# A change to a kernel

A Trainium2 kernel in raw Bass. Each change is traced through the code before it is run; then its result is given, and at the end why.

## The inputs

From the reference program:

~~~python
kernel_name = 'mk_seq_preln_d1_jaxref_r4_1ec1fd'
~~~

The reference program's inputs, by name, type and shape:

~~~text
L0_attn_u: float32 [2, 4096, 256]
L0_attn_W_in: float32 [4640, 256]
L0_attn_conv_w: float32 [4352, 4]
L0_attn_conv_b: float32 [4352]
L0_attn_z_bias: float32 [256]
L0_attn_D: float32 [32]
L0_attn_W_out: float32 [256, 256]
L0_ffn_weight: float32 [256, 256]
L0_ffn_bias: float32 [256]
L0_ffn_delta_w: float32 [256, 8]
L0_ffn_delta_act: float32 [1]
~~~

## The kernel

This version passes the check below. Parts that the changes do not touch are left out, as marked.

~~~python
from contextlib import ExitStack
import concourse.bass as bass
from concourse import mybir
ALU = mybir.AluOpType
ACT = mybir.ActivationFunctionType
F32, F16, BF16, I32 = mybir.dt.float32, mybir.dt.float16, mybir.dt.bfloat16, mybir.dt.int32
AX = mybir.AxisListType
P = 128
D = 256
KT = D // P
NH = 32
HD = D // NH
NS = 64
T = 512
Q = 64
NC = T // Q
NSUB = T // P
NP = NH // 2
TAPS = 4
HALO = 4
QUART = NH // 2 // NSUB
HT = T // 2
HX = P + HALO
QB = 32
NQB = D // QB
EPS = 1e-5
TINY = 1e-30
U_SCALE = 1024.0
W_EXP = 13
EXPONENT = 0x7F800000
MAGIC = 1.5 * 2.0 ** 22
LN2 = 0.6931471805599453
CH_B, CH_C, CH_Z, CH_A = D, D + NH * NS, D + 2 * NH * NS, 2 * D + 2 * NH * NS
PARTS = [(0, 0), (0, 1), (1, 0)]
class Steps:
    def __init__(self, sem, names, lead=0):
        self.sem, self.names, self.lead = sem, names.split(), lead
    def after(self, name, turn):
        return (turn + self.lead) * len(self.names) + self.names.index(name) + 1
    def turns(self, n):
        return (n + self.lead) * len(self.names)
class Dmas:
    def __init__(self, sem):
        self.sem = sem
    def done(self, n):
        return n * 16 + 16
def build(nc, u, w_in, conv_w, conv_b, z_bias, d_skip, w_out, f_w, f_b, f_dw, f_da, constf, constb, out):
    NB, L, _ = u.shape
    BPB = L // T
    NBLK = NB * BPB
    NG = NBLK * NP
    u_v = u.rearrange("b (n p) d -> (b n) p d", p=P)
    out_v = out.rearrange("b (n p) d -> (b n) p d", p=P)
    with ExitStack() as ctx:
        def sb(name, shape, dt=F32):
            return ctx.enter_context(nc.sbuf_tensor(name, shape, dt))
        def sem(name):
            return ctx.enter_context(nc.semaphore(name))
        wpair_d = nc.dram_tensor("wpair_d", [NP + 2, P, 2 * KT * 2 * P], F16).ap()
        par_d = nc.dram_tensor("par_d", [NP + 2, P, 10], F32).ap()
        cs_d = nc.dram_tensor("cs_d", [NBLK, NH, 3, T], BF16).ap()
        ecs_d = nc.dram_tensor("ecs_d", [NBLK, NH, T], F32).ap()
        y_d = nc.dram_tensor("y_d", [NG, P, 2 * Q], F32).ap()
        CF = sb("CF", [P, constf.shape[1]])
        CB = sb("CB", [P, 768], BF16)
# ... lines 66 to 73 left out
        WX = sb("WX", [P, 2, KT, 2, P], F16)
        WZ = sb("WZ", [P, 2, KT, 2, P], F16)
        WA = sb("WA", [P, 2, KT, 2, P], F16)
        PX = sb("PX", [P, 2, 5])
        UZ = sb("UZ", [P, 2])
        UA = sb("UA", [P, 2])
        ZB = sb("ZB", [P, 2])
        DSK = sb("DSK", [P, 2])
        WOT = sb("WOT", [P, 2, D])
        WQT = sb("WQT", [P, KT, 3, D], BF16)
        FBP = sb("FBP", [3, D], BF16)
        UT = [sb(f"UT{e}", [P, KT, 2, HALO + T], F16) for e in range(2)]
        X = [sb(f"X{e}", [P, NSUB, D]) for e in range(2)]
        WDT = [sb(f"WDT{e}", [P, NSUB, NH]) for e in range(2)]
        XS = [sb(f"XS{e}", [P, 2, T]) for e in range(2)]
        GZ = [sb(f"GZ{e}", [P, 2, T]) for e in range(2)]
        D0 = sb("D0", [P, 2 * NP, HD, NC + 1])
        SST = sb("SST", [P, NP, HD])
        POW = sb("POW", [P, 1])
        LNA = [sb("UA_in", [P, D]), sb("XN", [P, D]), sb("STA", [P, 6]), sb("MVA", [P, 2]),
               sb("VEA", [P, 1]), sb("RSTDA", [P, 1])]
        XT = sb("XT", [P, 2, P])
        ZT = sb("ZT", [P, 2, 2, P])
        AB = sb("AB", [NH, 8, P])
        CSP = sb("CSP", [NH, 3, P], BF16)
        DM = sb("DM", [NH, NP, 2])
        UC = sb("UC", [P, D])
        YL = sb("YL", [P, 2, 2, 2, Q])
        ECS = sb("ECS", [P, 2, P])
        GT = sb("GT", [P, 2, P])
        LNC = [sb("XR", [P, D]), sb("XNC", [P, D]), sb("STC", [P, 6]), sb("MVC", [P, 2]),
               sb("VEC", [P, 1]), sb("RSTDC", [P, 1])]
        QX = sb("QX", [P, 2 * D])
        QM = sb("QM", [P, 2 * D])
        QE = sb("QE", [P, 3, 2 * NQB])
        XQ = sb("XQ", [P, D], BF16)
        XQT = sb("XQT", [P, KT, P], BF16)
        OUT = sb("OUT", [P, D])
        WP = [sb(f"WP{e}", [P, 2, KT, 2, P], F16) for e in range(2)]
        PAR = [sb(f"PAR{e}", [P, 2, 5]) for e in range(2)]
        ROWS = [sb(f"ROWS{e}", [12, T], BF16) for e in range(2)]
        ROWM = [sb(f"ROWM{e}", [12, NSUB, 2, Q], BF16) for e in range(2)]
        BC = [sb(f"BC{e}", [P, 2, T]) for e in range(2)]
        XD = [sb(f"XD{e}", [P, NSUB, 80]) for e in range(2)]
        XW = [sb(f"XW{e}", [P, NSUB, 32]) for e in range(2)]
        YSB = [sb(f"YSB{e}", [P, 2 * Q]) for e in range(2)]
        BTK = sb("BTK", [P, NSUB, P])
        TAP = [sb(f"TAP{tile}", [P, T]) for tile in range(2)]
        LM = sb("LM", [P, T])
        MM = sb("MM", [P, T])
        DAT = sb("DAT", [P, HD, NC + 1])
        SC = sb("SC", [P, HD, NC + 1])
        SP = [sb(f"SP{e}", [P, NSUB, 96]) for e in range(2)]
        WR = sb("WR", [P, 2, D])
        CWR = sb("CWR", [P, 2, 5])
        WS = sb("WS", [P, 4, 2])
        WHL = sb("WHL", [P, 2, KT, 2, P], F16)
        WPAR = sb("WPAR", [P, 2, 5])
        WO = sb("WO", [P, 2, D])
        FW = sb("FW", [P, 2 * D])
        FDW = sb("FDW", [P, 2, NQB])
        FDA = sb("FDA", [P, 1])
        FS = sb("FS", [P, 3, 2 * NQB + 1])
        FB = sb("FB", [1, D])
        FBS = sb("FBS", [1, 3, D], BF16)
        FBR = sb("FBR", [1, 2, D])
        ps = [ctx.enter_context(nc.psum_tensor(f"ps{i}", [P, 2, 512], F32)) for i in range(4)]
        psB, psC = ps[0], ps[1]
# ... lines 142 to 153 left out
        ld_u, ld_uc = sem("ld_u"), sem("ld_uc")
        st_w, st_cs, st_out = Dmas(sem("st_w")), Dmas(sem("st_cs")), Dmas(sem("st_out"))
# ... lines 156 to 159 left out
        WP_DMAS, ROW_DMAS, Y_DMAS, CS_DMAS = 2, 3, 6, 2
        zeroed = sem("zeroed")
        w_dve = Steps(sem("w_dve"), "max floor expo scale undo scaled high low cw par", lead=1)
        w_pe = Steps(sem("w_pe"), "transposed")
        o_dve = Steps(sem("o_dve"), "wout amax floor expo inv inv2 step xs clip bits clamp up q wq wq2 wq3 "
                                    "p1 r1 p2 r2 p3 b1 s1 b2 s2 b3")
        o_act = Steps(sem("o_act"), "tanh down up")
        o_pe = Steps(sem("o_pe"), "wout wq")
        h_dve = Steps(sem("h_dve"), "halo")
        a_dve = Steps(sem("a_dve"), "stats aggr eps norm ut_low x20 x10 x00 x21 x11 x01 "
                                    "relu dt cs tail p1 r1 p2 r2 p3 dm d0", lead=1)
        a_act = Steps(sem("a_act"), "ut_high x30 x31 abs z0 z1 ez lz sig e ln wd ecs x_tok wdt", lead=1)
        a_pe = Steps(sem("a_pe"), "ut x a z x_tok wdt d0", lead=1)
        a_pool = Steps(sem("a_pool"), "rstd xs gate", lead=1)
        f_pe = Steps(sem("f_pe"), "b c", lead=2)
        f_act = Steps(sem("f_act"), "b3 b c3 c", lead=2)
        f_dve = Steps(sem("f_dve"), "b1 b c1 c", lead=2)
        f_pool = Steps(sem("f_pool"), "b xd xw c", lead=2)
        b_pe = Steps(sem("b_pe"), "b_tok n scores0 decay scores", lead=2)
        y_pe = Steps(sem("y_pe"), "y", lead=2)
        b_act = Steps(sem("b_act"), "b_tok l", lead=2)
        y_act = Steps(sem("y_act"), "y", lead=2)
        b_dve = Steps(sem("b_dve"), "carry dat scan sp save m", lead=2)
# ... lines 183 to 186 left out
        c_pool = Steps(sem("c_pool"), "yo yd yx gate rstd", lead=1)
        blk = ctx.enter_context(nc.Block())
        WTURNS = NP + 3
        N_CONST = 2 + 1 + 2 + 5 + 4
        def at(i):
            return bass.ds(i, 1)
        def run_blocks(engine, quarter, last, start=None):
            def begin(b, p):
                if start is not None:
                    start(b, p)
            begin(1, 1)
            quarter(0, 0, 0, True, False, True)
            with engine.Fori(1, NSUB) as i:
                quarter(0, i, 0, True, False, False)
            with engine.Fori(0, (NBLK - 2) // 2) as k:
                begin(k * 2 + 2, 0)
                with engine.Fori(0, NSUB) as i:
                    quarter(k * 2 + 1, i, 1, True, True, False)
                begin(k * 2 + 3, 1)
                with engine.Fori(0, NSUB) as i:
                    quarter(k * 2 + 2, i, 0, True, True, False)
            with engine.Fori(0, NSUB) as i:
                quarter(NBLK - 1, i, 1, False, True, False)
            last()
        @blk.sync
        def _(sync):
# ... lines 213 to 232 left out
            def load_rows(base0, base1, turn):
                sync.wait_ge(w_dve.sem, w_dve.turns(turn))
                for tile, rows in enumerate((base0, base1)):
                    sync.dma_start(WR[:, tile, :], w_in[rows]).then_inc(ld_w, 16)
            def load_conv(base0, base1):
                for tile, rows in enumerate((base0, base1)):
                    sync.dma_start(CWR[:, tile, 0:4], conv_w[rows]).then_inc(ld_w, 16)
                    sync.dma_start(CWR[:, tile, 4:5],
                                   conv_b[rows].rearrange("(p a) -> p a", a=1)).then_inc(ld_w, 16)
# ... lines 242 to 255 left out
            for i in range(3):
                sync.dma_start(FBP[i:i + 1, :], FBS[:, i, :]).then_inc(ld_fb, 16)
            sync.wait_ge(st_w.sem, st_w.done(NP * 2))
            sync.dma_start(wpair_d[NP:NP + 2], wpair_d[0:2]).then_inc(st_w.sem, 16)
            sync.dma_start(par_d[NP:NP + 2], par_d[0:2]).then_inc(st_w.sem, 16)
            sync.wait_ge(st_w.sem, st_w.done(NP * 2 + 2))
            def load_weights(e, s, g):
                sync.wait_ge(f_pe.sem, f_pe.after("c", g - 2))
                sync.dma_start(WP[e][:, :, :, :, :].rearrange("p t k a m -> p (t k a m)"),
                               wpair_d[s]).then_inc(ld_wp[e], 16)
                sync.wait_ge(f_dve.sem, f_dve.after("c", g - 2))
                sync.dma_start(PAR[e][:, :, :].rearrange("p a b -> p (a b)"), par_d[s]).then_inc(ld_wp[e], 16)
            def load_rows_of(e, g):
                sync.wait_ge(b_pe.sem, b_pe.after("decay", g - 2))
                rows = cs_d.rearrange("n h a t -> (n h) a t")[bass.ds(g * 2, 2)]
                sync.dma_start(ROWS[e][6:12, :], rows.rearrange("h a t -> (h a) t")).then_inc(ld_rows[e], 16)
                for half in range(2):
                    sync.dma_start(ROWM[e][half * 3:half * 3 + 3, :, :, :],
                                   rows.rearrange("h a (s c l) -> c a s h l", s=NSUB, c=2)[half]
                                   ).then_inc(ld_rows[e], 16)
            def store_y(e, g):
                sync.wait_ge(y_act.sem, y_act.after("y", g))
                sync.dma_start(y_d[g], YSB[e][:, :]).then_inc(st_y[e].sem, 16)
            def load_a(t):
                sync.wait_ge(a_dve.sem, a_dve.after("norm", t - 1))
                sync.dma_start(LNA[0][:, :], u_v[t % (NBLK * NSUB)]).then_inc(ld_u, 16)
            def store_sums(b, i, t):
                cols = bass.ds(i * P, P)
                sync.wait_ge(a_dve.sem, a_dve.after("p3", t))
                sync.dma_start(cs_d[b][:, :, cols], CSP[:, :, :]).then_inc(st_cs.sem, 16)
                sync.wait_ge(a_act.sem, a_act.after("ecs", t))
                sync.dma_start(ecs_d[b][:, cols], AB[:, 6, :]).then_inc(st_cs.sem, 16)
            def load_c(b, i, t):
                for e in range(2):
                    sync.wait_ge(st_y[e].sem, st_y[e].done(b * (NP // 2) + NP // 2))
                sync.wait_ge(c_pool.sem, c_pool.after("gate", t - 1))
                for ct in range(2):
                    pairs = y_d[bass.ds(b * NP + ct * (NP // 2), NP // 2)].rearrange("g (s c q) x -> s c g q x", s=NSUB, c=2)
# ... lines 294 to 298 left out
                sync.wait_ge(c_dve.sem, c_dve.after("res", t - 1))
                sync.dma_start(UC[:, :], u_v[t]).then_inc(ld_uc, 16)
            def store_c(t):
                sync.wait_ge(c_dve.sem, c_dve.after("out", t))
                sync.dma_start(out_v[t], OUT[:, :]).then_inc(st_out.sem, 16)
            def quarter(b, i, p, a, c, first):
                t, j, g = b * NSUB + i, i * QUART, b * NP + i * QUART
                for s in range(QUART):
                    e = s % 2
                    if s == 0:
                        sync.wait_ge(st_cs.sem, st_cs.done((b + 1) * (NSUB * CS_DMAS)))
                    load_rows_of(e, g + s)
                    if s == 1 and a:
# ... lines 312 to 327 left out
            def last():
                store_y(0, NG - 2)
                store_y(1, NG - 1)
# ... lines 331 to 334 left out
            for e in range(2):
                sync.wait_ge(ld_wp[e], (NG // 2 + 1) * (WP_DMAS * 16))
            sync.wait_ge(st_out.sem, st_out.done(NBLK * NSUB))
        def norm_stats(dve, steps, turn, buffers):
            src, _, st, mv, ve, _ = buffers
            nc.vector.bn_stats(st[:, :], src[:, :]).then_inc(steps.sem, 1)
            dve.wait_ge(steps.sem, steps.after("stats", turn))
            nc.vector.memset(ve[:, :], EPS)
            nc.vector.bn_aggr(mv[:, :], st[:, :]).then_inc(steps.sem, 1)
            dve.wait_ge(steps.sem, steps.after("aggr", turn))
            nc.vector.tensor_tensor(ve[:, :], ve[:, :], mv[:, 1:2], ALU.add).then_inc(steps.sem, 1)
        def norm_apply(dve, steps, turn, buffers, root):
            src, dst, _, mv, _, rstd = buffers
            dve.wait_ge(root.sem, root.after("rstd", turn))
            nc.vector.tensor_scalar(dst[:, :], src[:, :], mv[:, 0:1], rstd[:, :], ALU.subtract, ALU.mult
                                    ).then_inc(steps.sem, 1)
        def quantise(dve, steps, turn, src, n, down):
            def then(ins, name):
                ins.then_inc(steps.sem, 1)
                dve.wait_ge(steps.sem, steps.after(name, turn))
            q, m = QX[:, 0:n * QB], QM[:, 0:n * QB]
            e, inv, step = QE[:, 0, 0:n], QE[:, 1, 0:n], QE[:, 2, 0:n]
            def blocks(ap):
                return ap.rearrange("p (n q) -> p n q", q=QB)
# ... lines 359 to 375 left out
        def conv_taps(dve, steps, turn, tap, par, dst, names):
            for k, name in zip(reversed(range(len(names))), names):
                nc.vector.scalar_tensor_tensor(dst, tap(k), par[:, k:k + 1], dst,
                                               ALU.mult, ALU.add).then_inc(steps.sem, 1)
                if k:
                    dve.wait_ge(steps.sem, steps.after(name, turn))
        def halves(ap):
            return ap.rearrange("p (h t) -> p h t", h=2)
        def pair_tap(ps_tile):
            return lambda k: ps_tile[:, :, k + 1:k + 1 + HT]
        def x_tap(ct):
            return lambda k: psX[:, ct * HX + k + 1:ct * HX + k + 1 + P]
        @blk.vector
        def _(dve):
# ... lines 390 to 397 left out
            def prepare(turn, loads, dst, undo, par):
                def then(ins, name):
                    ins.then_inc(w_dve.sem, 1)
                    dve.wait_ge(w_dve.sem, w_dve.after(name, turn))
                dve.wait_ge(ld_w, loads)
# ... lines 403 to 423 left out
            with dve.Fori(0, NP) as j:
                dve.wait_ge(st_w.sem, st_w.done(j * 2))
                prepare(j, j * 96 + 96, WHL, WS[:, 2, :], WPAR)
            prepare(NP, NP * 96 + 96, WX, WS[:, 2, :], PX)
            prepare(NP + 1, NP * 96 + 96 + 32, WZ, UZ[:, :], None)
            prepare(NP + 2, NP * 96 + 96 + 48, WA, UA[:, :], None)
            def then(ins, name):
                ins.then_inc(o_dve.sem, 1)
                dve.wait_ge(o_dve.sem, o_dve.after(name, 0))
            dve.wait_ge(ld_const, N_CONST * 16)
# ... lines 434 to 446 left out
            then(v.tensor_copy(WQT[:, :, 0, :], t), "p1")
            then(v.tensor_tensor(r, t, WQT[:, :, 0, :], ALU.subtract), "r1")
            then(v.tensor_copy(WQT[:, :, 1, :], r), "p2")
            then(v.tensor_tensor(r, r, WQT[:, :, 1, :], ALU.subtract), "r2")
            then(v.tensor_copy(WQT[:, :, 2, :], r), "p3")
# ... lines 452 to 459 left out
            def conv_b(e, g):
                dve.wait_ge(f_pool.sem, f_pool.after("b", g))
                conv_taps(dve, f_dve, g, pair_tap(psB), PAR[e][:, 0, :], halves(BC[e][:, 0, :]), ("b1", "b"))
            def conv_c(e, g):
                dve.wait_ge(f_pool.sem, f_pool.after("c", g))
                conv_taps(dve, f_dve, g, pair_tap(psC), PAR[e][:, 1, :], halves(BC[e][:, 1, :]), ("c1", "c"))
            def back(e, slot, d_slot, g):
                def after(name):
                    dve.wait_ge(b_dve.sem, b_dve.after(name, g))
                v.tensor_scalar(DAT[:, :, 0], SST[:, slot, :], keep[:, at(g)], None, ALU.mult).then_inc(b_dve.sem, 1)
                dve.wait_ge(b_pe.sem, b_pe.after("n", g))
                for h in range(2):
# ... lines 472 to 489 left out
            def halo(b, p):
                dve.wait_ge(a_dve.sem, a_dve.after("ut_low", b * NSUB - 1))
                dve.wait_ge(f_pe.sem, f_pe.after("c", b * NP - NP - 1))
                v.tensor_scalar(UT[p][:, :, :, 0:HALO], UT[1 - p][:, :, :, T:T + HALO], keep[:, at(b * NP)], None,
                                ALU.mult).then_inc(h_dve.sem, 1)
            def a_then(t):
                def then(ins, name):
                    ins.then_inc(a_dve.sem, 1)
                    dve.wait_ge(a_dve.sem, a_dve.after(name, t))
                return then
            def a_stats(t):
                dve.wait_ge(ld_u, t * 16 + 16)
                norm_stats(dve, a_dve, t, LNA)
            def a_low(p, i, t):
                dve.wait_ge(a_pe.sem, a_pe.after("ut", t))
                dve.wait_ge(a_act.sem, a_act.after("ut_high", t))
                cols = bass.ds(i * P + HALO, P)
                v.scalar_tensor_tensor(UT[p][:, :, 1, cols], psU.rearrange("p (k t) -> p k t", k=KT), U_SCALE,
                                       UT[p][:, :, 0, cols], ALU.mult, ALU.subtract).then_inc(a_dve.sem, 1)
            def a_conv(t):
                dve.wait_ge(a_act.sem, a_act.after("abs", t))
                for ct in range(2):
                    conv_taps(dve, a_dve, t, x_tap(ct), PX[:, ct, :], XT[:, ct, :],
                              (f"x2{ct}", f"x1{ct}", f"x0{ct}"))
            def a_sums(t):
                then = a_then(t)
                dve.wait_ge(a_pe.sem, a_pe.after("a", t))
                dve.wait_ge(a_act.sem, a_act.after("ln", t))
                then(v.tensor_scalar(AB[:, 0, :], psA, UA[0:NH, 0:1], 0.0, ALU.mult, ALU.max), "relu")
                then(v.scalar_tensor_tensor(AB[:, 4, :], AB[:, 0, :], -1.0, AB[:, 3, :],
                                            ALU.mult, ALU.subtract), "dt")
                then(v.tensor_tensor_scan(AB[:, 5, :], csreset, AB[:, 4, :], 0.0, ALU.mult, ALU.add), "cs")
                cs = AB[:, 5, :].rearrange("h (c l) -> h c l", l=Q)
                v.tensor_tensor(AB[:, 7, :].rearrange("h (c l) -> h c l", l=Q),
                                cs[:, :, Q - 1:Q].broadcast_to([NH, 2, Q]), cs,
                                ALU.subtract).then_inc(a_dve.sem, 1)
                dve.wait_ge(st_cs.sem, st_cs.done(t * CS_DMAS))
                then(v.tensor_copy(CSP[:, 0, :], AB[:, 5, :]), "p1")
                then(v.tensor_tensor(AB[:, 2, :], AB[:, 5, :], CSP[:, 0, :], ALU.subtract), "r1")
                then(v.tensor_copy(CSP[:, 1, :], AB[:, 2, :]), "p2")
                then(v.tensor_tensor(AB[:, 3, :], AB[:, 2, :], CSP[:, 1, :], ALU.subtract), "r2")
                v.tensor_copy(CSP[:, 2, :], AB[:, 3, :]).then_inc(a_dve.sem, 1)
            def a_chunks(t):
                dve.wait_ge(a_act.sem, a_act.after("ecs", t))
                ends = AB[:, 6, :].rearrange("h (a c l) -> h a c l", a=1, l=Q)[:, :, :, Q - 1]
                v.tensor_tensor(DM[:, :, :], ends.broadcast_to([NH, NP, 2]),
                                maskj.unsqueeze(2).broadcast_to([NH, NP, 2]), ALU.mult
                                ).then_inc(a_dve.sem, 1)
            def a_d0(p, i, t):
                dve.wait_ge(a_pe.sem, a_pe.after("d0", t))
                d = psD0.rearrange("n (j a c) -> n j a c", a=1, c=2)
                chunks = bass.ds(i * 2 + 1, 2)
# ... lines 542 to 546 left out
                else:
                    i = v.tensor_scalar(D0[:, 1:NP + 1, :, chunks], d.broadcast_to([P, NP, HD, 2]),
                                        1.0, None, ALU.mult)
                i.then_inc(a_dve.sem, 1)
            def c_res(t):
                dve.wait_ge(ld_uc, t * 16 + 16)
                dve.wait_ge(c_pe.sem, c_pe.after("proj", t))
                v.tensor_tensor(LNC[0][:, :], psO, UC[:, :], ALU.add).then_inc(c_dve.sem, 1)
                dve.wait_ge(c_dve.sem, c_dve.after("res", t))
                norm_stats(dve, c_dve, t, LNC)
            def c_quant(t):
                norm_apply(dve, c_dve, t, LNC, c_pool)
                dve.wait_ge(c_dve.sem, c_dve.after("norm", t))
                quantise(dve, c_dve, t, LNC[1][:, :], NQB, FS[:, 2, 2 * NQB:2 * NQB + 1])
                v.tensor_tensor(XQ[:, :].rearrange("p (n q) -> p n q", q=QB),
                                QX[:, 0:D].rearrange("p (n q) -> p n q", q=QB),
                                QE[:, 2, 0:NQB].unsqueeze(2).broadcast_to([P, NQB, QB]), ALU.mult
                                ).then_inc(c_dve.sem, 1)
            def c_out(t):
                dve.wait_ge(c_pe.sem, c_pe.after("ffn", t))
                dve.wait_ge(st_out.sem, st_out.done(t))
                v.tensor_tensor(OUT[:, :], psO, LNC[0][:, :], ALU.add).then_inc(c_dve.sem, 1)
            def quarter(b, i, p, a, c, first):
# ... lines 570 to 612 left out
        def _(pool):
            g_ = nc.gpsimd
            pool.wait_ge(ld_const, N_CONST * 16)
            g_.memset(POW[:], -0.5).then_inc(zeroed, 1)
            pool.sem_inc(f_pool.sem, f_pool.turns(0))
            pool.sem_inc(a_pool.sem, a_pool.turns(0))
            pool.sem_inc(c_pool.sem, c_pool.turns(0))
            def add_tap(e, tile, g):
                name = "bc"[tile]
                pool.wait_ge(f_act.sem, f_act.after(name, g))
                g_.tensor_tensor(BC[e][:, tile, :], BC[e][:, tile, :], TAP[tile][:, :], ALU.add
                                 ).then_inc(f_pool.sem, 1)
            def operands(e, p, j, g):
                pool.wait_ge(y_pe.sem, y_pe.after("y", g - 2))
                for half in range(2):
                    rows = slice(half * Q, (half + 1) * Q)
                    xd = XD[e][rows, :, :].rearrange("p s (h x) -> p s h x", h=2)
                    i = g_.tensor_copy(xd[:, :, :, half * 16:half * 16 + HD],
                                       X[p][rows, :, bass.ds(j * 16, 16)].rearrange("p s (h q) -> p s h q", q=HD))
                i.then_inc(f_pool.sem, 1)
                for half in range(2):
                    rows = slice(half * Q, (half + 1) * Q)
                    i = g_.tensor_tensor(
                        XW[e][rows, :, half * 16:half * 16 + 16].rearrange("p s (h q) -> p s h q", q=HD),
                        X[p][rows, :, bass.ds(j * 16, 16)].rearrange("p s (h q) -> p s h q", q=HD),
                        WDT[p][rows, :, bass.ds(j * 2, 2)].unsqueeze(3).broadcast_to([Q, NSUB, 2, HD]), ALU.mult)
                i.then_inc(f_pool.sem, 1)
            def root(waits, dst, steps, t):
                pool.wait_ge(waits.sem, waits.after("eps", t))
                g_.tensor_tensor(dst[5][:, :], dst[4][:, :], POW[:, :], ALU.pow).then_inc(steps.sem, 1)
            def a_gate(p, i, t):
                cols = bass.ds(i * P, P)
                pool.wait_ge(a_dve.sem, a_dve.after("x01", t))
                g_.tensor_tensor(XS[p][:, :, cols], XT[:, :, :], DSK[:, :].unsqueeze(2).broadcast_to([P, 2, P]),
                                 ALU.mult).then_inc(a_pool.sem, 1)
                pool.wait_ge(a_act.sem, a_act.after("sig", t))
                g_.tensor_tensor(GZ[p][:, :, cols], ZT[:, 0, :, :], ZT[:, 1, :, :], ALU.mult
                                 ).then_inc(a_pool.sem, 1)
            def c_gate(p, i, t):
                def then(ins, name):
                    ins.then_inc(c_pool.sem, 1)
                    pool.wait_ge(c_pool.sem, c_pool.after(name, t))
                y = GT[:, :, :].rearrange("p a (c l) -> p (a c) l", l=Q)
                yl = YL[:, :, :, :, :].rearrange("p a c w l -> p (a c) w l")
                cols = bass.ds(i * P, P)
                pool.wait_ge(ld_y, (t + 1) * (Y_DMAS * 16))
                pool.wait_ge(c_pe.sem, c_pe.after("proj", t - 1))
                then(g_.tensor_tensor(y, yl[:, :, 1, :], ECS[:, :, :].rearrange("p a (c l) -> p (a c) l", l=Q),
                                      ALU.mult), "yo")
                then(g_.tensor_tensor(y, y, yl[:, :, 0, :], ALU.add), "yd")
                then(g_.tensor_tensor(GT[:, :, :], GT[:, :, :], XS[p][:, :, cols], ALU.add), "yx")
                g_.tensor_tensor(GT[:, :, :], GT[:, :, :], GZ[p][:, :, cols], ALU.mult
                                 ).then_inc(c_pool.sem, 1)
            def quarter(b, i, p, a, c, first):
                t, j, g = b * NSUB + i, i * QUART, b * NP + i * QUART
                ta, tc = t + NSUB, t - NSUB
                for s in range(QUART):
                    if s == 0:
                        pool.wait_ge(a_act.sem, a_act.after("wdt", b * NSUB + (NSUB - 1)))
                    add_tap(s % 2, 0, g + s)
                    pool.wait_ge(f_pool.sem, f_pool.after("b", g + s))
                    operands(s % 2, p, j + s, g + s)
                    pool.wait_ge(f_pool.sem, f_pool.after("xw", g + s))
                    if s == 0 and a:
                        root(a_dve, LNA, a_pool, ta)
                    add_tap(s % 2, 1, g + s)
                    if s == 2 and c:
                        c_gate(1 - p, i, tc)
                    if s == 2 and c:
                        root(c_dve, LNC, c_pool, tc)
                    if s == 3 and a:
                        a_gate(1 - p, i, ta)
            with pool.Fori(0, NSUB) as i:
                root(a_dve, LNA, a_pool, i)
                a_gate(0, i, i)
            run_blocks(pool, quarter, lambda: None)
            with pool.Fori(0, NSUB) as i:
                c_gate(1, i, i + (NBLK - 1) * NSUB)
                root(c_dve, LNC, c_pool, i + (NBLK - 1) * NSUB)
        @blk.scalar
        def _(act):
            a_ = nc.scalar
            act.wait_ge(ld_const, N_CONST * 16)
            a_.activation(FS[:, 0, 0:2 * NQB], FDW[:, :, :].rearrange("p a b -> p (a b)"), ACT.Tanh, scale=4.0)
# ... lines 697 to 706 left out
            def conv_begin(tap, par, dst):
                return a_.activation(dst, tap(3), ACT.Identity, bias=par[:, 4:5], scale=par[:, 3:4])
            def conv_start(e, g, tile):
                name, t, steps, used = (("b", psB, b_pe, "scores"), ("c", psC, y_pe, "y"))[tile]
                act.wait_ge(steps.sem, steps.after(used, g - 2))
                act.wait_ge(f_pe.sem, f_pe.after(name, g))
                conv_begin(pair_tap(t), PAR[e][:, tile, :], halves(BC[e][:, tile, :])).then_inc(f_act.sem, 1)
                act.wait_ge(f_pool.sem, f_pool.after(name, g - 1))
                a_.activation(halves(TAP[tile][:, :]), pair_tap(t)(2), ACT.Copy, scale=PAR[e][:, tile, 2:3]
                              ).then_inc(f_act.sem, 1)
            def b_tokens(g):
                act.wait_ge(b_pe.sem, b_pe.after("b_tok", g))
                a_.activation(BTK[:, :, :].rearrange("p s c -> p (s c)"), psT, ACT.Copy).then_inc(b_act.sem, 1)
            def decays(g):
                act.wait_ge(b_pe.sem, b_pe.after("decay", g))
                act.wait_ge(b_dve.sem, b_dve.after("m", g - 1))
                a_.activation(LM[:, :], psT, ACT.Exp).then_inc(b_act.sem, 1)
            def outputs(e, h, g):
                act.wait_ge(y_pe.sem, y_pe.after("y", g))
                act.wait_ge(st_y[e].sem, st_y[e].done(h))
                a_.activation(YSB[e][:, :], psS[:, 0:P], ACT.Copy).then_inc(y_act.sem, 1)
            def a_high(p, i, t):
                act.wait_ge(a_pe.sem, a_pe.after("ut", t))
                a_.activation(UT[p][:, :, 0, bass.ds(i * P + HALO, P)], psU.rearrange("p (k t) -> p k t", k=KT),
                              ACT.Copy, scale=U_SCALE).then_inc(a_act.sem, 1)
            def a_begin(t):
                act.wait_ge(a_pool.sem, a_pool.after("gate", t - 1))
                act.wait_ge(a_pe.sem, a_pe.after("a", t))
                for ct in range(2):
                    conv_begin(x_tap(ct), PX[:, ct, :], XT[:, ct, :]).then_inc(a_act.sem, 1)
                a_.activation(AB[:, 1, :], psA, ACT.Abs, scale=UA[0:NH, 0:1]).then_inc(a_act.sem, 1)
                act.wait_ge(a_pe.sem, a_pe.after("z", t))
                for ct in range(2):
                    a_.activation(ZT[:, 0, ct, :], psZ[:, ct * P:(ct + 1) * P], ACT.Identity, bias=ZB[:, ct:ct + 1],
                                  scale=UZ[:, ct:ct + 1]).then_inc(a_act.sem, 1)
            def a_exps(t):
                def then(ins, name):
                    ins.then_inc(a_act.sem, 1)
                    act.wait_ge(a_act.sem, a_act.after(name, t))
                act.wait_ge(a_act.sem, a_act.after("z1", t))
                then(a_.activation(ZT[:, 1, :, :], ZT[:, 0, :, :], ACT.Exp, scale=-1.0), "ez")
                then(a_.activation(ZT[:, 1, :, :], ZT[:, 1, :, :], ACT.Ln, bias=1.0), "lz")
                a_.activation(ZT[:, 1, :, :], ZT[:, 1, :, :], ACT.Exp, scale=-1.0).then_inc(a_act.sem, 1)
                then(a_.activation(AB[:, 2, :], AB[:, 1, :], ACT.Exp, scale=-1.0), "e")
                a_.activation(AB[:, 3, :], AB[:, 2, :], ACT.Ln, bias=1.0).then_inc(a_act.sem, 1)
            def a_decays(t):
                act.wait_ge(a_dve.sem, a_dve.after("tail", t))
                a_.activation(AB[:, 1, :], AB[:, 7, :], ACT.Exp).then_inc(a_act.sem, 1)
                act.wait_ge(st_cs.sem, st_cs.done(t * CS_DMAS))
                a_.activation(AB[:, 6, :], AB[:, 5, :], ACT.Exp).then_inc(a_act.sem, 1)
            def a_tokens(p, i, t):
                act.wait_ge(a_pe.sem, a_pe.after("wdt", t))
                a_.activation(X[p][:, bass.ds(i, 1), :], psZ.unsqueeze(1), ACT.Copy).then_inc(a_act.sem, 1)
                a_.activation(WDT[p][:, bass.ds(i, 1), :], psW.unsqueeze(1), ACT.Copy).then_inc(a_act.sem, 1)
            def c_tokens(t):
                act.wait_ge(c_pe.sem, c_pe.after("xqt", t))
                a_.activation(XQT[:, :, :].rearrange("p k t -> p (k t)"), psQ, ACT.Copy).then_inc(c_act.sem, 1)
# ... lines 764 to 786 left out
                    if s == 3 and c:
                        c_tokens(tc)
            with act.Fori(0, NSUB) as i:
                a_high(0, i, i)
                a_begin(i)
                a_exps(i)
                a_decays(i)
                a_tokens(0, i, i)
            def last():
                b_tokens(NG - 1)
                outputs(0, NG // 2 - 1, NG - 2)
                decays(NG - 1)
                outputs(1, NG // 2 - 1, NG - 1)
            run_blocks(act, quarter, last)
            with act.Fori(0, NSUB) as i:
                c_tokens(i + (NBLK - 1) * NSUB)
        @blk.tensor
        def _(pe):
            mm = nc.tensor.matmul
            pe.wait_ge(ld_const, N_CONST * 16)
            def transpose(dst, src, idt=None):
                k = src.shape[0]
                return nc.tensor.transpose(dst, src, (ident if idt is None else idt)[0:k, 0:k])
            def transpose_rows(turn):
                pe.wait_ge(w_dve.sem, w_dve.after("scaled", turn))
                for tile in range(2):
                    for k in range(KT):
                        o = (tile * KT + k) * P
                        i = transpose(ps[0][:, 0, o:o + P], QX[:, o:o + P])
                i.then_inc(w_pe.sem, 1)
# ... lines 817 to 835 left out
            pe.wait_ge(ld_fb, 48)
            pe.wait_ge(o_dve.sem, o_dve.after("b3", 0))
            def products(dst, w, utp, cols):
                n = 0
                for k in range(KT):
                    for wp, up in PARTS:
                        i = mm(dst, w[:, k, wp, :], utp[:, k, up, cols], start=n == 0, stop=n == KT * len(PARTS) - 1)
                        n += 1
                return i
            def project(ps_tile, w, p):
                for half in range(2):
                    i = products(ps_tile[:, half, 0:HALO + HT], w, UT[p], slice(half * HT, half * HT + HALO + HT))
                return i
            def project_b(e, p, h, g):
                pe.wait_ge(ld_wp[e], (h + 1) * (WP_DMAS * 16))
                pe.wait_ge(f_dve.sem, f_dve.after("b", g - 1))
                project(psB, WP[e][:, 0], p).then_inc(f_pe.sem, 1)
            def project_c(e, p, g):
                pe.wait_ge(f_dve.sem, f_dve.after("c", g - 1))
                project(psC, WP[e][:, 1], p).then_inc(f_pe.sem, 1)
            def scores(e, h):
                for sub in range(NSUB):
                    for half in range(2):
                        t = sub * P + half * Q
                        o = (sub * 2 + h) * Q
                        i = mm(psS[half * Q:(half + 1) * Q, o:o + Q], BC[e][h * NS:(h + 1) * NS, 0, t:t + Q],
                               BC[e][h * NS:(h + 1) * NS, 1, t:t + Q], start=True, stop=True)
                return i
            def outputs(e, g):
                pe.wait_ge(y_act.sem, y_act.after("y", g - 1))
                pe.wait_ge(b_dve.sem, b_dve.after("m", g))
                for sub in range(NSUB):
                    for half in range(2):
                        t = sub * P + half * Q
                        mm(psS[sub * 32:(sub + 1) * 32, Q:2 * Q], SP[e][:, sub, half * 32:(half + 1) * 32],
                           BC[e][:, 1, t:t + Q], start=half == 0, stop=half == 1)
                for sub in range(NSUB):
                    for hh in range(2):
                        i = mm(psS[sub * 32:(sub + 1) * 32, 0:Q], XD[e][:, sub, hh * 32:(hh + 1) * 32],
                               MM[:, (sub * 2 + hh) * Q:(sub * 2 + hh + 1) * Q], start=hh == 0, stop=hh == 1)
                i.then_inc(y_pe.sem, 1)
            def tokens(e, g):
                pe.wait_ge(f_dve.sem, f_dve.after("b", g))
                pe.wait_ge(b_act.sem, b_act.after("l", g - 1))
                for sub in range(NSUB):
                    i = transpose(psT[:, sub * P:(sub + 1) * P], BC[e][:, 0, sub * P:(sub + 1) * P])
                i.then_inc(b_pe.sem, 1)
            def states(e, g):
                pe.wait_ge(f_pool.sem, f_pool.after("xw", g))
                pe.wait_ge(b_dve.sem, b_dve.after("dat", g - 1))
                pe.wait_ge(b_act.sem, b_act.after("b_tok", g))
                for sub in range(NSUB):
                    i = mm(psN[:, sub * 32:(sub + 1) * 32], BTK[:, sub, :], XW[e][:, sub, :], start=True, stop=True)
                i.then_inc(b_pe.sem, 1)
            def scores_and_decays(e, h, g):
                pe.wait_ge(f_dve.sem, f_dve.after("c", g))
                pe.wait_ge(y_act.sem, y_act.after("y", g - 1))
                scores(e, 0).then_inc(b_pe.sem, 1)
                pe.wait_ge(ld_rows[e], (h + 1) * (ROW_DMAS * 16))
                mm(psT, identb, negmask, start=True, stop=False, skip_group_check=True)
                for sub in range(NSUB):
                    if sub == NSUB - 1:
                        pe.wait_ge(b_pe.sem, b_pe.after("scores0", g))
                    i = mm(psT[:, sub * P:(sub + 1) * P], ROWS[e][:, sub * P:(sub + 1) * P],
                           ROWM[e][:, sub, :, :].rearrange("r h l -> r (h l)"), start=False,
                           stop=sub == NSUB - 1, skip_group_check=True)
                i.then_inc(b_pe.sem, 1)
                scores(e, 1).then_inc(b_pe.sem, 1)
            def a_transpose(t):
                pe.wait_ge(a_dve.sem, a_dve.after("norm", t))
                for k in range(KT):
                    i = transpose(psU[:, k * P:(k + 1) * P], LNA[1][:, k * P:(k + 1) * P])
                i.then_inc(a_pe.sem, 1)
            def a_project(p, i, t, g):
                pe.wait_ge(a_act.sem, a_act.after("ut_high", t))
                pe.wait_ge(a_dve.sem, a_dve.after("ut_low", t))
                for ct in range(2):
                    x = products(psX[:, ct * HX:(ct + 1) * HX], WX[:, ct], UT[p], bass.ds(i * P, HX))
                x.then_inc(a_pe.sem, 1)
                products(psA, WA[:, 0, :, :, 0:NH], UT[p], bass.ds(i * P + HALO, P)).then_inc(a_pe.sem, 1)
                if g is None:
                    pe.wait_ge(a_act.sem, a_act.after("wdt", t - 1))
                else:
                    pe.wait_ge(b_act.sem, b_act.after("l", g))
# ... lines 920 to 922 left out
            def a_tokens(t):
                pe.wait_ge(a_dve.sem, a_dve.after("x01", t))
                pe.wait_ge(a_act.sem, a_act.after("wd", t))
                for ct in range(2):
                    i = transpose(psZ[:, ct * P:(ct + 1) * P], XT[:, ct, :])
                i.then_inc(a_pe.sem, 1)
                transpose(psW, AB[:, 1, :]).then_inc(a_pe.sem, 1)
            def a_chunks(t):
                pe.wait_ge(a_dve.sem, a_dve.after("dm", t))
                mm(psD0, selh, DM[:, :, :].rearrange("h j c -> h (j c)"), start=True, stop=True
                   ).then_inc(a_pe.sem, 1)
            def c_project(t):
                pe.wait_ge(c_dve.sem, c_dve.after("out", t - 1))
                pe.wait_ge(c_pool.sem, c_pool.after("gate", t))
                for ct in range(2):
                    i = mm(psO, GT[:, ct, :], WOT[:, ct, :], start=ct == 0, stop=ct == 1)
                i.then_inc(c_pe.sem, 1)
            def c_transpose(t):
                pe.wait_ge(c_act.sem, c_act.after("xqt", t - 1))
                pe.wait_ge(c_dve.sem, c_dve.after("xq", t))
                for k in range(KT):
                    i = transpose(psQ[:, k * P:(k + 1) * P], XQ[:, k * P:(k + 1) * P], identb)
                i.then_inc(c_pe.sem, 1)
            def c_linear(t):
                pe.wait_ge(c_act.sem, c_act.after("xqt", t))
                mm(psO, onesb, FBP[:, :], start=True, stop=False)
                for k in range(KT):
                    for part in range(3):
                        i = mm(psO, XQT[:, k, :], WQT[:, k, part, :], start=False,
                               stop=k == KT - 1 and part == 2)
                i.then_inc(c_pe.sem, 1)
            def quarter(b, i, p, a, c, first):
                t, g, h = b * NSUB + i, b * NP + i * QUART, b * (NP // 2) + i * (QUART // 2)
                ta, tc = t + NSUB, t - NSUB
                def freed0():
                    last_a = ta - 1 if a else NBLK * NSUB - 1
                    pe.wait_ge(a_act.sem, a_act.after("wdt", last_a))
                    pe.wait_ge(a_dve.sem, a_dve.after("d0", last_a))
                    if c:
                        pe.wait_ge(c_act.sem, c_act.after("xqt", tc - 1))
                        pe.wait_ge(c_dve.sem, c_dve.after("out", tc - 1))
                def late1():
                    if a:
                        a_project(1 - p, i, ta, g)
                def freed2():
                    if a:
                        pe.wait_ge(a_act.sem, a_act.after("z1", ta))
                def late2():
                    if c:
                        pe.wait_ge(b_dve.sem, b_dve.after("dat", g + 1))
                        c_project(tc)
                def freed3():
                    if c:
                        pe.wait_ge(c_dve.sem, c_dve.after("res", tc))
                def late3():
                    pe.wait_ge(b_act.sem, b_act.after("l", g + 2))
                    if c:
                        c_transpose(tc)
                    if a:
                        a_tokens(ta)
                    pe.wait_ge(b_dve.sem, b_dve.after("dat", g + 2))
                    if a:
                        a_chunks(ta)
                    if c:
                        c_linear(tc)
                freed = (freed0, lambda: None, freed2, freed3)
                late = (lambda: None, late1, late2, late3)
                for s in range(QUART):
                    e, hs = s % 2, h + s // 2
                    if not (first and s == 0):
                        freed[s]()
                        tokens(1 - e, g + s - 1)
                    project_b(e, p, hs, g + s)
                    if not (first and s == 0):
                        states(1 - e, g + s - 1)
                    if not (first and s < 2):
                        outputs(e, g + s - 2)
                    if s == 1 and a:
                        a_transpose(ta)
                    if not (first and s == 0):
                        scores_and_decays(1 - e, hs - 1 + e, g + s - 1)
                    project_c(e, p, g + s)
                    late[s]()
            def last():
                pe.wait_ge(c_act.sem, c_act.after("xqt", (NBLK - 1) * NSUB - 1))
                pe.wait_ge(c_dve.sem, c_dve.after("out", (NBLK - 1) * NSUB - 1))
                tokens(1, NG - 1)
                states(1, NG - 1)
                outputs(0, NG - 2)
                scores_and_decays(1, NG // 2 - 1, NG - 1)
                outputs(1, NG - 1)
            with pe.Fori(0, NSUB) as i:
                a_transpose(i)
                a_project(0, i, i, None)
                a_tokens(i)
                a_chunks(i)
            run_blocks(pe, quarter, last)
            with pe.Fori(0, NSUB) as i:
# ... lines 1021 to 1023 left out
_INS = ["L0_attn_u", "L0_attn_W_in", "L0_attn_conv_w", "L0_attn_conv_b", "L0_attn_z_bias", "L0_attn_D",
# ... lines 1025 to 1046 left out
def kernel(**inputs):
# ... lines 1048 to 1053 left out
    def give(name, a):
        arrays[name] = a
        args.append(nc.dram_tensor(name, a.shape, mybir.dt.from_np(a.dtype), kind="ExternalInput").ap())
# ... lines 1057 to 1062 left out
    out = nc.dram_tensor("out_0", [n_batch, length, D], F32, kind="ExternalOutput").ap()
# ... lines 1064 to 1067 left out
~~~

## The check

Each version is built for the chip and then run in the instruction-level simulator with its race detector on. The run must end, and the outputs must be finite and agree with the reference within bounds. A version can fail by a data race, a semaphore race, a deadlock, NaN or inf, wrong values, a read of memory that it has not written, or a refusal by the build. The simulator fills memory that was never written with NaN and refuses most reads of bytes that still belong to an earlier tile. The race detector takes semaphore waits and drains, with what follows from them, as order. Queue order serves between TensorE's matmuls and transposes, except in the row-tile case below; on another engine it does not order a compute instruction's write after an earlier compute instruction's read, whatever the distance. It also counts as data races, when nothing orders them, two engines on one PSUM bank and 32-partition quadrant, reads included; two matmuls from different row tiles of one tiling mode into one bank and quadrant; and two Pool instructions in which different Q7 cores both read or both write the same 16 partitions, the cores being counted from each operand's start partition. A wait on an engine's compute instruction covers its earlier compute instructions. Most reads of SBUF or PSUM bytes last written under another tensor's name are refused, padding included.

## Change 1, to the kernel above

~~~diff
--- before.py
+++ after.py
@@ -167,10 +167,10 @@
         o_pe = Steps(sem("o_pe"), "wout wq")
         h_dve = Steps(sem("h_dve"), "halo")
         a_dve = Steps(sem("a_dve"), "stats aggr eps norm ut_low x20 x10 x00 x21 x11 x01 "
-                                    "relu dt cs tail p1 r1 p2 r2 p3 dm d0", lead=1)
+                                    "relu dt cs tail dm d0", lead=1)
         a_act = Steps(sem("a_act"), "ut_high x30 x31 abs z0 z1 ez lz sig e ln wd ecs x_tok wdt", lead=1)
         a_pe = Steps(sem("a_pe"), "ut x a z x_tok wdt d0", lead=1)
-        a_pool = Steps(sem("a_pool"), "rstd xs gate", lead=1)
+        a_pool = Steps(sem("a_pool"), "rstd p1 r1 p2 r2 p3 xs gate", lead=1)
         f_pe = Steps(sem("f_pe"), "b c", lead=2)
         f_act = Steps(sem("f_act"), "b3 b c3 c", lead=2)
         f_dve = Steps(sem("f_dve"), "b1 b c1 c", lead=2)
@@ -277,11 +277,12 @@
                 sync.wait_ge(y_act.sem, y_act.after("y", g))
                 sync.dma_start(y_d[g], YSB[e][:, :]).then_inc(st_y[e].sem, 16)
             def load_a(t):
+                src = u_v[t % (NBLK * NSUB)]
                 sync.wait_ge(a_dve.sem, a_dve.after("norm", t - 1))
-                sync.dma_start(LNA[0][:, :], u_v[t % (NBLK * NSUB)]).then_inc(ld_u, 16)
+                sync.dma_start(LNA[0][:, :], src).then_inc(ld_u, 16)
             def store_sums(b, i, t):
                 cols = bass.ds(i * P, P)
-                sync.wait_ge(a_dve.sem, a_dve.after("p3", t))
+                sync.wait_ge(a_pool.sem, a_pool.after("p3", t))
                 sync.dma_start(cs_d[b][:, :, cols], CSP[:, :, :]).then_inc(st_cs.sem, 16)
                 sync.wait_ge(a_act.sem, a_act.after("ecs", t))
                 sync.dma_start(ecs_d[b][:, cols], AB[:, 6, :]).then_inc(st_cs.sem, 16)
@@ -523,12 +524,6 @@
                 v.tensor_tensor(AB[:, 7, :].rearrange("h (c l) -> h c l", l=Q),
                                 cs[:, :, Q - 1:Q].broadcast_to([NH, 2, Q]), cs,
                                 ALU.subtract).then_inc(a_dve.sem, 1)
-                dve.wait_ge(st_cs.sem, st_cs.done(t * CS_DMAS))
-                then(v.tensor_copy(CSP[:, 0, :], AB[:, 5, :]), "p1")
-                then(v.tensor_tensor(AB[:, 2, :], AB[:, 5, :], CSP[:, 0, :], ALU.subtract), "r1")
-                then(v.tensor_copy(CSP[:, 1, :], AB[:, 2, :]), "p2")
-                then(v.tensor_tensor(AB[:, 3, :], AB[:, 2, :], CSP[:, 1, :], ALU.subtract), "r2")
-                v.tensor_copy(CSP[:, 2, :], AB[:, 3, :]).then_inc(a_dve.sem, 1)
             def a_chunks(t):
                 dve.wait_ge(a_act.sem, a_act.after("ecs", t))
                 ends = AB[:, 6, :].rearrange("h (a c l) -> h a c l", a=1, l=Q)[:, :, :, Q - 1]
@@ -640,12 +635,24 @@
             def root(waits, dst, steps, t):
                 pool.wait_ge(waits.sem, waits.after("eps", t))
                 g_.tensor_tensor(dst[5][:, :], dst[4][:, :], POW[:, :], ALU.pow).then_inc(steps.sem, 1)
+            def a_parts(t):
+                def then(ins, name):
+                    ins.then_inc(a_pool.sem, 1)
+                    pool.wait_ge(a_pool.sem, a_pool.after(name, t))
+                pool.wait_ge(a_dve.sem, a_dve.after("cs", t))
+                pool.wait_ge(st_cs.sem, st_cs.done(t * CS_DMAS))
+                then(g_.tensor_copy(CSP[:, 0, :], AB[:, 5, :]), "p1")
+                then(g_.tensor_tensor(AB[:, 2, :], AB[:, 5, :], CSP[:, 0, :], ALU.subtract), "r1")
+                then(g_.tensor_copy(CSP[:, 1, :], AB[:, 2, :]), "p2")
+                then(g_.tensor_tensor(AB[:, 3, :], AB[:, 2, :], CSP[:, 1, :], ALU.subtract), "r2")
+                then(g_.tensor_copy(CSP[:, 2, :], AB[:, 3, :]), "p3")
             def a_gate(p, i, t):
                 cols = bass.ds(i * P, P)
                 pool.wait_ge(a_dve.sem, a_dve.after("x01", t))
+                pool.wait_ge(a_act.sem, a_act.after("sig", t))
+                g_.memset(POW[:], -0.5)
                 g_.tensor_tensor(XS[p][:, :, cols], XT[:, :, :], DSK[:, :].unsqueeze(2).broadcast_to([P, 2, P]),
                                  ALU.mult).then_inc(a_pool.sem, 1)
-                pool.wait_ge(a_act.sem, a_act.after("sig", t))
                 g_.tensor_tensor(GZ[p][:, :, cols], ZT[:, 0, :, :], ZT[:, 1, :, :], ALU.mult
                                  ).then_inc(a_pool.sem, 1)
             def c_gate(p, i, t):
@@ -670,6 +677,9 @@
                     if s == 0:
                         pool.wait_ge(a_act.sem, a_act.after("wdt", b * NSUB + (NSUB - 1)))
                     add_tap(s % 2, 0, g + s)
+                    if s == 2 and c:
+                        c_gate(1 - p, i, tc)
+                        pool.wait_ge(c_pool.sem, c_pool.after("gate", tc))
                     pool.wait_ge(f_pool.sem, f_pool.after("b", g + s))
                     operands(s % 2, p, j + s, g + s)
                     pool.wait_ge(f_pool.sem, f_pool.after("xw", g + s))
@@ -677,13 +687,14 @@
                         root(a_dve, LNA, a_pool, ta)
                     add_tap(s % 2, 1, g + s)
                     if s == 2 and c:
-                        c_gate(1 - p, i, tc)
-                    if s == 2 and c:
                         root(c_dve, LNC, c_pool, tc)
+                    if s == 2 and a:
+                        a_parts(ta)
                     if s == 3 and a:
                         a_gate(1 - p, i, ta)
             with pool.Fori(0, NSUB) as i:
                 root(a_dve, LNA, a_pool, i)
+                a_parts(i)
                 a_gate(0, i, i)
             run_blocks(pool, quarter, lambda: None)
             with pool.Fori(0, NSUB) as i:
@@ -793,8 +804,8 @@
                 a_decays(i)
                 a_tokens(0, i, i)
             def last():
+                outputs(0, NG // 2 - 1, NG - 2)
                 b_tokens(NG - 1)
-                outputs(0, NG // 2 - 1, NG - 2)
                 decays(NG - 1)
                 outputs(1, NG // 2 - 1, NG - 1)
             run_blocks(act, quarter, last)
@@ -842,8 +853,10 @@
                         i = mm(dst, w[:, k, wp, :], utp[:, k, up, cols], start=n == 0, stop=n == KT * len(PARTS) - 1)
                         n += 1
                 return i
-            def project(ps_tile, w, p):
+            def project(ps_tile, w, p, middle=None):
                 for half in range(2):
+                    if half and middle is not None:
+                        middle()
                     i = products(ps_tile[:, half, 0:HALO + HT], w, UT[p], slice(half * HT, half * HT + HALO + HT))
                 return i
             def project_b(e, p, h, g):
@@ -852,7 +865,8 @@
                 project(psB, WP[e][:, 0], p).then_inc(f_pe.sem, 1)
             def project_c(e, p, g):
                 pe.wait_ge(f_dve.sem, f_dve.after("c", g - 1))
-                project(psC, WP[e][:, 1], p).then_inc(f_pe.sem, 1)
+                project(psC, WP[e][:, 1], p,
+                        lambda: pe.wait_ge(y_act.sem, y_act.after("y", g - 2))).then_inc(f_pe.sem, 1)
             def scores(e, h):
                 for sub in range(NSUB):
                     for half in range(2):
@@ -888,8 +902,6 @@
                     i = mm(psN[:, sub * 32:(sub + 1) * 32], BTK[:, sub, :], XW[e][:, sub, :], start=True, stop=True)
                 i.then_inc(b_pe.sem, 1)
             def scores_and_decays(e, h, g):
-                pe.wait_ge(f_dve.sem, f_dve.after("c", g))
-                pe.wait_ge(y_act.sem, y_act.after("y", g - 1))
                 scores(e, 0).then_inc(b_pe.sem, 1)
                 pe.wait_ge(ld_rows[e], (h + 1) * (ROW_DMAS * 16))
                 mm(psT, identb, negmask, start=True, stop=False, skip_group_check=True)
@@ -999,16 +1011,18 @@
                         outputs(e, g + s - 2)
                     if s == 1 and a:
                         a_transpose(ta)
+                    project_c(e, p, g + s)
                     if not (first and s == 0):
                         scores_and_decays(1 - e, hs - 1 + e, g + s - 1)
-                    project_c(e, p, g + s)
                     late[s]()
             def last():
                 pe.wait_ge(c_act.sem, c_act.after("xqt", (NBLK - 1) * NSUB - 1))
                 pe.wait_ge(c_dve.sem, c_dve.after("out", (NBLK - 1) * NSUB - 1))
+                outputs(0, NG - 2)
+                pe.wait_ge(f_dve.sem, f_dve.after("c", NG - 1))
+                pe.wait_ge(y_act.sem, y_act.after("y", NG - 2))
                 tokens(1, NG - 1)
                 states(1, NG - 1)
-                outputs(0, NG - 2)
                 scores_and_decays(1, NG // 2 - 1, NG - 1)
                 outputs(1, NG - 1)
             with pe.Fori(0, NSUB) as i:
~~~

### Trace

1. Hunks in order.
- Step names: `p1 r1 p2 r2 p3` move from `a_dve` to `a_pool`.
- `load_a` hoists `src`; `store_sums` waits on `a_pool` p3.
- `a_sums` loses the CSP split and its `st_cs` wait.
- New Pool `a_parts` (AB rows 2, 3, 5; CSP). `a_gate` waits for sig earlier and gains `g_.memset(POW[:], -0.5)`.
- Pool `quarter`: `c_gate` goes before `operands` with a gate wait; `a_parts` at s == 2; `a_parts` also in the opening loop.
- ACT `last`: `outputs` before `b_tokens`.
- PE: `project` gets a middle wait; `scores_and_decays` loses two waits; `project_c` goes before it; `last` is reordered.

2. Counts. `a_dve` now has 17 names: 11 through x01, then relu, dt, cs, tail, dm, d0. `a_sums` gives four increments, `a_chunks` one, `a_d0` one. `a_pool` has 8: rstd from `root`, five from `a_parts`, two from `a_gate`. The new memset carries no increment. For t=0, p1 is 1*8+2=10 and gate is 16; `pool.sem_inc(a_pool.sem, a_pool.turns(0))` supplies the first 8. The order root, parts, gate holds in the opening loop and in a quarter (s = 0, 2, 3). Counts agree.

3. Can AB rows 2 and 3 be overwritten while in use? Pool waits for cs(t). DVE reached cs after dt, and dt after ln(t), so ACT is done with row 2 and DVE with row 3. Next turn, ACT writes row 2 (e) and row 3 (ln) after `a_begin` waits for gate(t), which follows p3(t). Row 5 is rewritten by cs(t+1), behind ln(t+1), hence behind gate(t). For t=0, 1 and the last turn the chain is the same, so these rows are ordered.

4. CSP. `pool.wait_ge(st_cs.sem, st_cs.done(t * CS_DMAS))` comes before p1; t=1 needs 48, which covers both stores of turn 0 beyond the initial 16 that the formula assumes. The store waits for p3(t). Every step of the split waits for the one before. Operands are SBUF, 32 partitions from 0, so cores 0 and 1 keep their own 16. No PSUM is touched.

5. Does the Pool reordering mix cores? `operands` on rows 64 to 127 counts cores from partition 64, so full-height instructions must be separated from it. Before it stand the gate wait and `pool.wait_ge(f_pool.sem, f_pool.after("b", g + s))`; after it the wait on xw, which covers xd. Closed by these waits.

6. Could Pool at s == 2 block? `a_parts(ta)` needs cs(ta). The PE issues a(ta) in `late1`, at s=1. Where DVE calls `a_sums`, ACT calls `a_exps` and sync calls `load_c` lies in the partly omitted `quarter`s, so no cycle is shown and none is assumed.

7. PE order. At group G, `project_c(G)` waits for f_dve c(G-1), then, before its second half, for y_act y(G-2). `scores_and_decays(G-1)` formerly waited for c(G-1) and y(G-2): the same two values. For G=1: c(0) and y(-1), the latter met by lead 2. A middle case, G=10: c(9), y(8). At the end, `last` waits for c(NG-1) and y(NG-2) explicitly after `outputs(0, NG - 2)`. ACT's `last` now serves y(NG-2) first, so no cycle arises there. psC itself is free once c(G-1) is reached. The aliases of the other PSUM views are in omitted lines and are not judged. The scores0 wait between the row tiles remains.

8. The added memset writes POW, which `root` reads as an exponent on the same engine. Can it overtake an earlier read? In a quarter, `root(a_dve, ...)` at s=0 and `root(c_dve, ...)` at s=2 come before the f_pool waits of s=3, on later Pool instructions, so both reads are covered. In the opening loop, `a_parts` waits for p1 after `root(i)`, which covers that read. The write after the read is closed.

9. Is the next read of POW ordered after the memset? Between quarters, the next s=0 has `add_tap`, then waits for b and xw, then `root`; covered. The opening loop differs:
   `a_gate(0, i, i)`: memset POW, XS product, GZ product;
   next trip: `pool.wait_ge(waits.sem, waits.after("eps", t))`, then `root` reads POW.
For i=0 the only wait between memset(0) and root(1) is eps(1). Does eps(1) imply that memset(0) completed? It follows DVE `norm_stats(1)`, which follows ld_u(1), which follows norm(0), which follows rstd(0); and rstd(0) lies before memset(0). DVE's turn-0 work needs ln(0), ecs(0) and d0(0). ACT reaches ecs(0) through sig, ln and tail without gate(0), and PE reaches d0(0) through dm(0). `store_sums(0)` waits only for p3(0), issued before the memset. The first wait on gate(0) is in ACT `a_begin(1)`, downstream of ut(1) and hence of rstd(1) itself.

10. So no printed semaphore chain carries memset(0) to root(1). The same holds for root(2) and root(3). After the last trip, `run_blocks` waits for f_pool first, so that boundary is fine. The omitted DVE opening lines could add a wait, but no printed code shows one.

11. Does queue order suffice instead? XS and GZ stand in between, and each Q7 core handles its own partitions in order. The Trainium skill's GPSIMD page requires a wait where a different core wrote the data; it does not say that consecutive instructions on one core are ordered through SBUF. Between compute instructions, the check takes waits and drains as order, with a queue-order exception for TensorE only. Pool's XS and GZ instructions are neither. The value rewritten is the same -0.5, so numbers would stay right; only the access is unordered.

12. Remaining places: `load_a`'s hoisted source is address arithmetic only. `c_gate` reads XS and GZ of the other parity, rewritten at s=3 behind the later f_pool waits; ordered.

13. Weighing: the split, the step counts and the PE swap close. The memset of POW followed by the next opening trip's `root` has no wait that covers it, and this pair is met early, before any block runs. Some doubt remains whether same-core Pool order at that distance is accepted, and the `quarter` placement is unseen. The forecast is a data race on POW.

Verdict before the run: it fails with a data race (chance of passing: 39 in 100).

### Result

The version failed with a data race.

~~~text
RaceCondition: Single-core race (core 0)
READ(POW) without proper synchronization with prior op WRITE(POW) which is Pool instruction #13, but this READ is only synchronized with Pool instructions through #12.
Prior Instruction I-3890 :  PL Memset wait:S[a_act]>=R[Pool_tmp_3887] out=[dt.float32@POW_set:[[1, 128], [1, 1]]] mode=Const constant=3204448256 
Current Instruction I-3849 :  PL TensorTensor wait:S[a_dve]>=R[Pool_tmp_3846] out=[dt.float32@RSTDA_set:[[1, 128], [1, 1]]] in=[dt.float32@VEA_set:[[1, 128], [1, 1]], dt.float32@POW_set:[[1, 128], [1, 1]]] op=AluOpType.pow  update:S[a_pool]++1
~~~

## Trying a fix

Steps 9 and 10 found it: Pool #13, I-3890, is `a_gate`'s memset; I-3849 is the next trip's `root`, synchronized only through #12. The opening memset already supplies -0.5 and no printed line alters it, so removing the redundant write cures the fault without another wait.

~~~diff
--- before.py
+++ after.py
@@ -651,5 +651,4 @@
                 pool.wait_ge(a_dve.sem, a_dve.after("x01", t))
                 pool.wait_ge(a_act.sem, a_act.after("sig", t))
-                g_.memset(POW[:], -0.5)
                 g_.tensor_tensor(XS[p][:, :, cols], XT[:, :, :], DSK[:, :].unsqueeze(2).broadcast_to([P, 2, P]),
                                  ALU.mult).then_inc(a_pool.sem, 1)
~~~

With the memset gone, POW is written once before every `root`, as in the passing kernel, so the reported pair cannot recur. The memset carried no increment, so `a_pool` still counts eight steps per turn. The split, the earlier sig wait and the PE order stay. The main risk is a hidden deadlock: `a_parts` at s == 2 depends on where the left-out DVE quarter calls `a_sums`. That risk looks modest. Chance of passing: 82 in 100.

The patched version passed the check.

The run confirms that deleting the memset ends the race and leaves a version that passes; the patched version was not run on a chip. This cures the unordered access by removing it and adds no wait. It gives up only the rewrite of POW with the value already there. The deadlock over where `a_sums` stands, which the forecast feared from left-out lines, did not occur. No other printed place needs the mend.

## Why change 1 failed

The rule is the check's, confirmed by the run: on Pool, a read after a write needs a wait or a drain, directly or through what follows from it, that covers the write. Before the change, the only printed write of POW stood ahead of all the loops.

Only the checker objects: a read before or after the rewrite returns the same -0.5, and both accesses start at partition 0, so the same core serves each partition.

The trace in hindsight. Steps 9 and 10 decided it, and their finding holds apart from the words corrected below.

False words, none altering the result:
- Step 9, "waits only for p3(0)": `store_sums` also waits for `a_act.after("ecs", t)`, which does not depend on gate(0) either.
- Step 10, "`run_blocks` waits for f_pool first": the first wait is `a_act.after("wdt", ...)`, then f_act in `add_tap`; the f_pool waits for b and xw still precede `root`.
- Step 11, "it does not say": the GPSIMD page has a core start instruction N+1 as soon as it finishes its share of N.

The failing run settles the doubt of step 13: the check does not accept same-core Pool order here. The pass of the patched version shows, for the simulator, no cycle at the place left open in step 6 and no fault from the aliases left unjudged in step 7; both rest on omitted lines.

To carry over. When a change adds a write on Pool, follow the next read of those bytes, on the next trip of a loop too, back through its semaphore waits and drains and check that one covers the write; an equal value and the same queue did not satisfy this checker.
